# Completion signalling in the run-start compaction (DVE with SP) and an extra gate on ACT before the edge/expert chunk phase

A Trainium2 kernel in raw Bass, reviewed for correctness before it was run.

## The reference

~~~python
import numpy as np
import jax
import jax.numpy as jnp
def _softmax(x, axis=-1):
    return jax.nn.softmax(x, axis=axis)
def _gelu(x):
    return jax.nn.gelu(x, approximate=True)
def _silu(x):
    return jax.nn.silu(x)
def _sigmoid(x):
    return jax.nn.sigmoid(x)
def _layernorm(x, axis=-1, eps=1e-05):
    m = jnp.mean(x, axis=axis, keepdims=True)
    v = jnp.var(x, axis=axis, keepdims=True)
    return (x - m) / jnp.sqrt(v + eps)
def _scatter_add(tgt, idx, src, axis=0):
    return tgt.at[idx].add(src)
def _segment_sum(src, seg, n):
    return jax.ops.segment_sum(src, seg, n)
kernel_name = 'mk_metaformer_d1_conv_nchw256_r2_aac45d'
def setup_inputs(seed: int=0):
    np.random.seed(seed)
    _w = jnp.asarray
    def _rec_inputs():
        import jax
        import jax.numpy as jnp
        _gk = jax.random.key(seed)
        x = -0.000125 + 0.9999 * jax.random.normal(jax.random.fold_in(_gk, 1), (2, 128, 128, 128), jnp.float32)
        return x
    x = _rec_inputs()
    def _L0_conv_setup():
        import jax, jax.numpy as jnp
        import numpy as np
        B, C, H, W = (2, 128, 128, 128)
        NH = 8
        DK = C // NH
        WS = 8
        SS = 4
        L = WS * WS
        NW = H // WS * (W // WS)
        def _relative_position_index(ws):
            coords = np.stack(np.meshgrid(np.arange(ws), np.arange(ws), indexing='ij'))
            cf = coords.reshape(2, -1)
            rel = cf[:, :, None] - cf[:, None, :]
            rel = rel.transpose(1, 2, 0).astype(np.int64)
            rel[..., 0] += ws - 1
            rel[..., 1] += ws - 1
            rel[..., 0] *= 2 * ws - 1
            return rel.sum(-1)
        def _shift_attn_mask(h, w, ws, ss):
            img = np.zeros((h, w), dtype=np.float32)
            slices = (slice(0, -ws), slice(-ws, -ss), slice(-ss, None))
            cnt = 0
            for hs in slices:
                for wsl in slices:
                    img[hs, wsl] = cnt
                    cnt += 1
            m = img.reshape(h // ws, ws, w // ws, ws).transpose(0, 2, 1, 3).reshape(-1, ws * ws)
            diff = m[:, None, :] - m[:, :, None]
            return np.where(diff != 0, -100.0, 0.0).astype(np.float32)
        _REL_IDX = jnp.asarray(_relative_position_index(WS).reshape(-1))
        _ATTN_MASK = jnp.asarray(_shift_attn_mask(H, W, WS, SS))
        def _partition(t):
            t = t.reshape(B, C, H // WS, WS, W // WS, WS)
            t = t.transpose(0, 2, 4, 1, 3, 5)
            return t.reshape(B * NW, NH, DK, L)
        key = jax.random.key(seed)
        ks = jax.random.split(key, 5)
        return {'x': jax.random.normal(ks[0], (B, C, H, W), dtype=jnp.float32), 'Wq': jax.random.normal(ks[1], (C, C), dtype=jnp.float32) * 0.02, 'bq': jnp.zeros((C,), dtype=jnp.float32), 'Wkv': jax.random.normal(ks[2], (2 * C, C), dtype=jnp.float32) * 0.02, 'bkv': jnp.zeros((2 * C,), dtype=jnp.float32), 'Wproj': jax.random.normal(ks[3], (C, C), dtype=jnp.float32) * 0.02, 'bproj': jnp.zeros((C,), dtype=jnp.float32), 'bias_table': jax.random.normal(ks[4], ((2 * WS - 1) ** 2, NH), dtype=jnp.float32) * 0.02}
    _L0_conv_all = _L0_conv_setup()
    _L0_conv_in = {k: v for k, v in _L0_conv_all.items() if k in ('Wq', 'bq', 'Wkv', 'bkv', 'Wproj', 'bproj', 'bias_table')}
    del _L0_conv_all
    def _L0_ffn_setup():
        import jax, jax.numpy as jnp
        import numpy as np
        B, N, D = (16, 2048, 128)
        NUM_EXPERTS, TOP_K, HEADS = (4, 2, 4)
        N_EDGES = 524288
        LN_EPS = 1e-05
        def _layernorm(x, g, b):
            mu = x.mean(-1, keepdims=True)
            var = ((x - mu) ** 2).mean(-1, keepdims=True)
            return (x - mu) * jax.lax.rsqrt(var + LN_EPS) * g + b
        def _forward(x, edge_index, W_gat, att_src, att_dst, b_gat, ln_gamma, ln_beta, W1, b1, W2, b2):
            Bc, Nc, Dc = x.shape
            M = Bc * Nc
            x_flat = x.reshape(M, Dc)
            h = (x_flat @ W_gat).reshape(M, HEADS, NUM_EXPERTS)
            loops = jnp.arange(M, dtype=edge_index.dtype)
            src = jnp.concatenate([edge_index[0], loops])
            dst = jnp.concatenate([edge_index[1], loops])
            a_src = (h * att_src).sum(-1)
            a_dst = (h * att_dst).sum(-1)
            e = jax.nn.leaky_relu(a_src[src] + a_dst[dst], negative_slope=0.2)
            e_max = jax.ops.segment_max(e, dst, num_segments=M)
            ee = jnp.exp(e - e_max[dst])
            denom = jax.ops.segment_sum(ee, dst, num_segments=M)
            alpha = ee / (denom[dst] + 1e-16)
            msg = h[src] * alpha[:, :, None]
            agg = jax.ops.segment_sum(msg, dst, num_segments=M).reshape(M, HEADS * NUM_EXPERTS) + b_gat
            scores = _layernorm(agg, ln_gamma, ln_beta).reshape(M, HEADS, NUM_EXPERTS).mean(1)
            scores = scores.reshape(Bc, Nc, NUM_EXPERTS)
            topk_s, topk_i = jax.lax.top_k(scores, TOP_K)
            w = jax.nn.softmax(topk_s, axis=-1)
            out = jnp.zeros_like(x)
            for ei in range(NUM_EXPERTS):
                g = jnp.where(topk_i == ei, w, 0.0).sum(-1)
                hh = jax.nn.gelu(x @ W1[ei] + b1[ei], approximate=False)
                out = out + g[..., None] * (hh @ W2[ei] + b2[ei])
            return out
        key = jax.random.key(seed)
        ks = jax.random.split(key, 8)
        s = 0.05
        return {'x': jax.random.normal(ks[0], (B, N, D), jnp.float32), 'W_gat': jax.random.normal(ks[1], (D, HEADS * NUM_EXPERTS), jnp.float32) * s, 'att_src': jax.random.normal(ks[2], (HEADS, NUM_EXPERTS), jnp.float32) * s, 'att_dst': jax.random.normal(ks[3], (HEADS, NUM_EXPERTS), jnp.float32) * s, 'b_gat': jnp.zeros((HEADS * NUM_EXPERTS,), jnp.float32), 'ln_gamma': jnp.ones((HEADS * NUM_EXPERTS,), jnp.float32), 'ln_beta': jnp.zeros((HEADS * NUM_EXPERTS,), jnp.float32), 'W1': jax.random.normal(ks[4], (NUM_EXPERTS, D, 2 * D), jnp.float32) * s, 'b1': jnp.zeros((NUM_EXPERTS, 2 * D), jnp.float32), 'W2': jax.random.normal(ks[5], (NUM_EXPERTS, 2 * D, D), jnp.float32) * s, 'b2': jnp.zeros((NUM_EXPERTS, D), jnp.float32), 'edge_index': jax.random.randint(ks[6], (2, N_EDGES), 0, B * N, jnp.int32)}
    _L0_ffn_all = _L0_ffn_setup()
    _L0_ffn_in = {k: v for k, v in _L0_ffn_all.items() if k in ('W_gat', 'att_src', 'att_dst', 'b_gat', 'ln_gamma', 'ln_beta', 'W1', 'b1', 'W2', 'b2', 'edge_index')}
    del _L0_ffn_all
    return {'x': x, 'L0_conv_Wq': _L0_conv_in['Wq'], 'L0_conv_bq': _L0_conv_in['bq'], 'L0_conv_Wkv': _L0_conv_in['Wkv'], 'L0_conv_bkv': _L0_conv_in['bkv'], 'L0_conv_Wproj': _L0_conv_in['Wproj'], 'L0_conv_bproj': _L0_conv_in['bproj'], 'L0_conv_bias_table': _L0_conv_in['bias_table'], 'L0_ffn_W_gat': _L0_ffn_in['W_gat'], 'L0_ffn_att_src': _L0_ffn_in['att_src'], 'L0_ffn_att_dst': _L0_ffn_in['att_dst'], 'L0_ffn_b_gat': _L0_ffn_in['b_gat'], 'L0_ffn_ln_gamma': _L0_ffn_in['ln_gamma'], 'L0_ffn_ln_beta': _L0_ffn_in['ln_beta'], 'L0_ffn_W1': _L0_ffn_in['W1'], 'L0_ffn_b1': _L0_ffn_in['b1'], 'L0_ffn_W2': _L0_ffn_in['W2'], 'L0_ffn_b2': _L0_ffn_in['b2'], 'L0_ffn_edge_index': _L0_ffn_in['edge_index']}
def reference(x, L0_conv_Wq, L0_conv_bq, L0_conv_Wkv, L0_conv_bkv, L0_conv_Wproj, L0_conv_bproj, L0_conv_bias_table, L0_ffn_W_gat, L0_ffn_att_src, L0_ffn_att_dst, L0_ffn_b_gat, L0_ffn_ln_gamma, L0_ffn_ln_beta, L0_ffn_W1, L0_ffn_b1, L0_ffn_W2, L0_ffn_b2, L0_ffn_edge_index):
    import jax
    import jax.numpy as jnp
    def _L0_conv_ref(x, Wq, bq, Wkv, bkv, Wproj, bproj, bias_table):
        import jax, jax.numpy as jnp
        import numpy as np
        B, C, H, W = (2, 128, 128, 128)
        NH = 8
        DK = C // NH
        WS = 8
        SS = 4
        L = WS * WS
        NW = H // WS * (W // WS)
        def _relative_position_index(ws):
            coords = np.stack(np.meshgrid(np.arange(ws), np.arange(ws), indexing='ij'))
            cf = coords.reshape(2, -1)
            rel = cf[:, :, None] - cf[:, None, :]
            rel = rel.transpose(1, 2, 0).astype(np.int64)
            rel[..., 0] += ws - 1
            rel[..., 1] += ws - 1
            rel[..., 0] *= 2 * ws - 1
            return rel.sum(-1)
        def _shift_attn_mask(h, w, ws, ss):
            img = np.zeros((h, w), dtype=np.float32)
            slices = (slice(0, -ws), slice(-ws, -ss), slice(-ss, None))
            cnt = 0
            for hs in slices:
                for wsl in slices:
                    img[hs, wsl] = cnt
                    cnt += 1
            m = img.reshape(h // ws, ws, w // ws, ws).transpose(0, 2, 1, 3).reshape(-1, ws * ws)
            diff = m[:, None, :] - m[:, :, None]
            return np.where(diff != 0, -100.0, 0.0).astype(np.float32)
        _REL_IDX = jnp.asarray(_relative_position_index(WS).reshape(-1))
        _ATTN_MASK = jnp.asarray(_shift_attn_mask(H, W, WS, SS))
        def _partition(t):
            t = t.reshape(B, C, H // WS, WS, W // WS, WS)
            t = t.transpose(0, 2, 4, 1, 3, 5)
            return t.reshape(B * NW, NH, DK, L)
        q = jnp.einsum('oc,bchw->bohw', Wq, x) + bq[None, :, None, None]
        kv = jnp.einsum('oc,bchw->bohw', Wkv, x) + bkv[None, :, None, None]
        k, v = (kv[:, :C], kv[:, C:])
        q = jnp.roll(q, (-SS, -SS), axis=(2, 3))
        k = jnp.roll(k, (-SS, -SS), axis=(2, 3))
        v = jnp.roll(v, (-SS, -SS), axis=(2, 3))
        q, k, v = (_partition(q), _partition(k), _partition(v))
        attn = jnp.einsum('bhct,bhcs->bhts', q, k) * DK ** (-0.5)
        bias = bias_table[_REL_IDX].reshape(L, L, NH).transpose(2, 0, 1)
        attn = attn + bias[None]
        attn = attn.reshape(B, NW, NH, L, L) + _ATTN_MASK[None, :, None]
        attn = jax.nn.softmax(attn, axis=-1).reshape(B * NW, NH, L, L)
        out = jnp.einsum('bhts,bhcs->bhct', attn, v)
        out = out.reshape(B, H // WS, W // WS, C, WS, WS)
        out = out.transpose(0, 3, 1, 4, 2, 5).reshape(B, C, H, W)
        out = jnp.roll(out, (SS, SS), axis=(2, 3))
        out = jnp.einsum('oc,bchw->bohw', Wproj, out) + bproj[None, :, None, None]
        return out
    def _L0_ffn_ref(x, W_gat, att_src, att_dst, b_gat, ln_gamma, ln_beta, W1, b1, W2, b2, edge_index):
        import jax, jax.numpy as jnp
        import numpy as np
        B, N, D = (16, 2048, 128)
        NUM_EXPERTS, TOP_K, HEADS = (4, 2, 4)
        N_EDGES = 524288
        LN_EPS = 1e-05
        def _layernorm(x, g, b):
            mu = x.mean(-1, keepdims=True)
            var = ((x - mu) ** 2).mean(-1, keepdims=True)
            return (x - mu) * jax.lax.rsqrt(var + LN_EPS) * g + b
        def _forward(x, edge_index, W_gat, att_src, att_dst, b_gat, ln_gamma, ln_beta, W1, b1, W2, b2):
            Bc, Nc, Dc = x.shape
            M = Bc * Nc
            x_flat = x.reshape(M, Dc)
            h = (x_flat @ W_gat).reshape(M, HEADS, NUM_EXPERTS)
            loops = jnp.arange(M, dtype=edge_index.dtype)
            src = jnp.concatenate([edge_index[0], loops])
            dst = jnp.concatenate([edge_index[1], loops])
            a_src = (h * att_src).sum(-1)
            a_dst = (h * att_dst).sum(-1)
            e = jax.nn.leaky_relu(a_src[src] + a_dst[dst], negative_slope=0.2)
            e_max = jax.ops.segment_max(e, dst, num_segments=M)
            ee = jnp.exp(e - e_max[dst])
            denom = jax.ops.segment_sum(ee, dst, num_segments=M)
            alpha = ee / (denom[dst] + 1e-16)
            msg = h[src] * alpha[:, :, None]
            agg = jax.ops.segment_sum(msg, dst, num_segments=M).reshape(M, HEADS * NUM_EXPERTS) + b_gat
            scores = _layernorm(agg, ln_gamma, ln_beta).reshape(M, HEADS, NUM_EXPERTS).mean(1)
            scores = scores.reshape(Bc, Nc, NUM_EXPERTS)
            topk_s, topk_i = jax.lax.top_k(scores, TOP_K)
            w = jax.nn.softmax(topk_s, axis=-1)
            out = jnp.zeros_like(x)
            for ei in range(NUM_EXPERTS):
                g = jnp.where(topk_i == ei, w, 0.0).sum(-1)
                hh = jax.nn.gelu(x @ W1[ei] + b1[ei], approximate=False)
                out = out + g[..., None] * (hh @ W2[ei] + b2[ei])
            return out
        return _forward(x, edge_index, W_gat, att_src, att_dst, b_gat, ln_gamma, ln_beta, W1, b1, W2, b2)
    def _gn(v, G=32, eps=1e-05):
        B_, C_, H_, W_ = v.shape
        g = v.reshape(B_, G, C_ // G, H_, W_)
        m = jnp.mean(g, axis=(2, 3, 4), keepdims=True)
        s = jnp.var(g, axis=(2, 3, 4), keepdims=True)
        return ((g - m) / jnp.sqrt(s + eps)).reshape(v.shape)
    def _ln_c(v, eps=1e-06):
        m = jnp.mean(v, axis=1, keepdims=True)
        s = jnp.var(v, axis=1, keepdims=True)
        return (v - m) / jnp.sqrt(s + eps)
    def _ln_t(v, eps=1e-05):
        m = jnp.mean(v, axis=-1, keepdims=True)
        s = jnp.var(v, axis=-1, keepdims=True)
        return (v - m) / jnp.sqrt(s + eps)
    def _to_tokens(v):
        B_, C_, H_, W_ = v.shape
        return v.reshape(B_, C_, H_ * W_).transpose(0, 2, 1)
    def _from_tokens(t, like):
        B_, C_, H_, W_ = like.shape
        return t.transpose(0, 2, 1).reshape(B_, C_, H_, W_)
    x = x + _L0_conv_ref(_ln_c(x), L0_conv_Wq, L0_conv_bq, L0_conv_Wkv, L0_conv_bkv, L0_conv_Wproj, L0_conv_bproj, L0_conv_bias_table)
    t = _to_tokens(x)
    t = t + _L0_ffn_ref(_ln_t(t), L0_ffn_W_gat, L0_ffn_att_src, L0_ffn_att_dst, L0_ffn_b_gat, L0_ffn_ln_gamma, L0_ffn_ln_beta, L0_ffn_W1, L0_ffn_b1, L0_ffn_W2, L0_ffn_b2, L0_ffn_edge_index)
    x = _from_tokens(t, x)
    return x
_drawn_inputs = setup_inputs
def setup_inputs(seed=0):
    import zlib
    import numpy as np
    out = dict(_drawn_inputs(seed))
    spreads = {'L0_conv_bq': (0.0, 0.8),
     'L0_conv_bkv': (0.0, 0.1),
     'L0_conv_bproj': (0.0, 0.1),
     'L0_ffn_b_gat': (0.0, 0.1),
     'L0_ffn_ln_gamma': (1.0, 0.2),
     'L0_ffn_ln_beta': (0.0, 0.1),
     'L0_ffn_b1': (0.0, 0.1),
     'L0_ffn_b2': (0.0, 0.1)}
    factors = {'L0_conv_Wq': 8.0,
     'L0_conv_Wkv': 5.485,
     'L0_conv_bias_table': 26.543,
     'L0_ffn_att_dst': 11.813}
    for name, (base, spread) in spreads.items():
        noise = np.random.default_rng([zlib.crc32(name.encode()), seed]).standard_normal(out[name].shape)
        drawn = base * np.exp(spread * noise) if base else spread * noise
        out[name] = jnp.asarray(drawn.astype(out[name].dtype))
    for name, factor in factors.items():
        out[name] = (out[name] * factor).astype(out[name].dtype)
    return out
~~~

## The kernel before

This version failed with a data race:

~~~text
RaceCondition: Single-core race (core 0)
WRITE(scratch_i) without proper synchronization with prior op READ(scratch_i) which is DVE instruction #1394, but this WRITE is only synchronized with DVE instructions through #1376.
Prior Instruction I-2548 : DVE TensorScalarPtr wait:S[key_step]>=657 out=[dt.int32@key_b_set:[[4352, 128], [1, 4352]]] in=[dt.int32@key_a_set:[[4352, 128], [1, 4352]], 32767, dt.int32@scratch_i_set+4352:[[8704, 128], [1, 4352]]] op0=AluOpType.bitwise_and reverse0=False op1=AluOpType.bitwise_xor reverse1=False apply_transpose=False is_tensor_scalar_addr=False is_scalar_tensor_tensor=True is_tensor_tensor_scan=False negate_second_output=False  update:S[key_step]++1
Current Instruction I-10996 : ACT Activation wait:S[up_full]>=R[Activation_tmp_10993] out=[dt.float32@scratch_i_set+4352:[[8704, 128], [1, 512]]] in=[dt.float32@bank_set:[[4096, 128], [1, 512]], dt.float32@b1_s_set:[[8, 128], [1, 1]], 1, 0] func=ActivationFunctionType.Gelu  update:S[hidden]++1
~~~

Parts that the change does not touch are left out, as marked.

~~~python
from contextlib import ExitStack
import numpy as np
import concourse.bass as bass
from concourse import mybir
F32 = mybir.dt.float32
BF16 = mybir.dt.bfloat16
I32 = mybir.dt.int32
U32 = mybir.dt.uint32
ALU = mybir.AluOpType
ACT = mybir.ActivationFunctionType
AX = mybir.AxisListType.X
P = 128
C = 128
IMGS, H, W = 2, 128, 128
M = IMGS * H * W
NH, DK, WS, SS = 8, 16, 8, 4
L = WS * WS
NWIN = W // WS
STRIPS = IMGS * H // WS
STOK = WS * W
HTOK = STOK // 2
REL = (2 * WS - 1) ** 2
EDGES = 524288
EC = EDGES // P
TC = M // P
MERGED = EDGES + M
GH, NE = 4, 4
GC = GH * NE
ROW = GC + 2 * GH
FF = 256
SRC_BITS = 15
KEY_BASE = 256
U = 64
BIG = 1.0e30
LN_C_EPS, LN_T_EPS, DEN_EPS = 1e-6, 1e-5, 1e-16
CONST = {}
# ... lines 37 to 42 left out
CONST_COLS = _at
EMPTY_BITS = 20
def constants():
# ... lines 46 to 70 left out
    put("shift_mask", np.tile(masks.transpose(1, 0, 2).reshape(L, 4 * L), (2, 1)))
# ... lines 72 to 82 left out
N_LOADS = 18
ROUNDS = STRIPS + 2
GROUPS = 8
QUADS = 8
DEEP = 4
UNROLL = 3
USES = 10
FIRST_ALL = 2
FIRST_TURN = 8
LEVELS = 8
SLOTS = 4
SLOT_WEIGHT = (1.1, 1.0, 1.8, 2.0)
# ... lines 95 to 112 left out
OPEN = 4
# ... lines 114 to 121 left out
def program(nc, x, wq_t, bq, wkv_t, bkv, wproj_t, bproj, bias_table, w_gat, att_src, att_dst, b_gat, ln_gamma,
            ln_beta, w1, b1, w2, b2, edges, const, rel_hot, out):
    node_rows = nc.dram_tensor("node_rows", (M, ROW), F32, kind="Internal").ap()
    edge_rows = nc.dram_tensor("edge_rows", (MERGED, ROW), F32, kind="Internal").ap()
    x1_dram = nc.dram_tensor("x1_dram", (C, M), F32, kind="Internal").ap()
    xn_dram = nc.dram_tensor("xn_dram", (C, M), F32, kind="Internal").ap()
    line = nc.dram_tensor("line", (MERGED + EDGES,), I32, kind="Internal").ap()
    y_dram = nc.dram_tensor("y_dram", (M // P, P, NE * C), F32, kind="Internal").ap()
    with ExitStack() as ctx:
        scopes = [ctx]
        def sb(name, shape, dt=F32):
            return scopes[-1].enter_context(nc.sbuf_tensor(name, shape, dt))
        def sem(name):
            return ctx.enter_context(nc.semaphore(name))
        bank = ctx.enter_context(nc.psum_tensor("bank", [P, 8, 512], F32))
# ... lines 137 to 178 left out
        zeros_stored = sem("zeros_stored")
        dst_ready = sem("dst_ready")
        edges_met = sem("edges_met")
        ramp_loaded = sem("ramp_loaded")
        place_step = sem("place_step")
        moved_made = sem("moved_made")
        moved_stored = sem("moved_stored")
        moved_loaded = sem("moved_loaded")
# ... lines 187 to 277 left out
        idx = [sb(f"idx{b}", [P, U], I32) for b in range(2)]
        places = keys[0][:, :].bitcast(I32)
        moved = sb("moved", [P, EC + TC], I32)
        packed_i = sb("packed_i", [P, 2, P], I32)
        packed_f = sb("packed_f", [P, 2, P])
# ... lines 283 to 351 left out
        def dve_setup(d):
# ... lines 353 to 368 left out
            d.settle()
            e.sem_inc(setup_done, 1)
        def make_keys(d):
            e = d.eng
# ... lines 373 to 384 left out
            d.settle()
            e.sem_inc(keys_made, 1)
        def first_cross_step(d, level):
            e = d.eng
# ... lines 389 to 414 left out
        def ask_turn(d):
            d.settle()
            d.eng.sem_inc(turn_asked, 1)
        def sort_slot(d, t, q):
            e = d.eng
# ... lines 420 to 468 left out
        def finish_sort(d):
# ... lines 470 to 486 left out
            d.settle()
            e.sem_inc(sorted_, 1)
        def destinations(d):
            e = d.eng
# ... lines 491 to 496 left out
            d.settle()
            e.sem_inc(dst_ready, 1)
        def pass_over(e, semaphore, before, n):
            e.wait_ge(semaphore, before + OPEN)
            e.sem_inc(semaphore, n)
        def has(t):
            return 0 <= t < STRIPS, 0 <= t - 1 < STRIPS, 0 <= t - 2 < STRIPS
        def round_dve(e, t, d, own):
            _, has_n, has_c = has(t)
            par = (t - 2) % UNROLL
            def scores(g):
# ... lines 508 to 528 left out
                e.tensor_tensor(pr, pr, row_max[:, g].rearrange("p w h -> p (w h)").unsqueeze(2)
                                .broadcast_to([P, 32, L]), ALU.subtract).then_inc(centered, 1)
            def inverse_sum(g):
                if not has_n:
# ... lines 533 to 613 left out
        def round_pe(e, t, k, strips, loads, turns=0, across=None, back=None):
# ... lines 615 to 618 left out
            def skip(u):
                free(u)
                e.sem_inc(full[u % 2], 1)
                e.sem_inc(evac[u % 2], 1)
            def bk(u):
                return bank[:, 6 + u % 2, :]
# ... lines 625 to 840 left out
                for g in range(2):
                    wins = slice(8 * g, 8 * g + 8)
                    wait_full(e, t, 14 + 2 * g)
                    src = bank[:, 6, :].rearrange("p (w t) -> p w t", t=L)
                    e.activation(q2[:, wins, 0, :], src, ACT.Identity, bias=vec[:, 4:5], scale=con("even"))
                    e.activation(q2[:, wins, 1, :], src, ACT.Identity, bias=vec[:, 5:6],
                                 scale=con("odd")).then_inc(evac[0], 1)
                    wait_full(e, t, 15 + 2 * g)
                    src = bank[:, 7, :].rearrange("p (w t) -> p w t", t=L)
                    e.activation(k2[:, wins, 0, :], src, ACT.Identity, bias=vec[:, 7:8], scale=con("pair_even"))
                    e.activation(k2[:, wins, 1, :], src, ACT.Identity, bias=vec[:, 8:9],
                                 scale=con("pair_odd")).then_inc(evac[1], 1)
            exponentials(1)
            if across:
                turn_act(e, turns, False)
        def round_pool(e, t, k, strips):
            has_m, has_n, has_c = strips
            now, last = k, (k - 2) % UNROLL
            for j in range(2):
                if not has_m:
                    pass_over(e, xn_done, t * 4 + j, 1)
                    continue
                e.wait_ge(rstd_ready, t * 4 + j + 1 + OPEN)
                if not isinstance(t, int) or t > 0:
                    e.wait_ge(full[1], t * USES - (USES - 6) + OPEN)
                a = xc[0][:, j].rearrange("c (i w) -> c i w", w=W)
                s = rstd[0][:, j].rearrange("c (i w) -> c i w", w=W)
                o = xw[now][:, :, 4 * j:4 * j + 4, :].rearrange("c w i j -> c i w j")
                mid = slice(SS, SS + (NWIN - 1) * WS)
                e.tensor_tensor(o[:, :, 0:NWIN - 1, :], a[:, :, mid].rearrange("c i (w j) -> c i w j", j=WS),
                                s[:, :, mid].rearrange("c i (w j) -> c i w j", j=WS), ALU.mult)
                e.tensor_tensor(o[:, :, NWIN - 1, 0:SS], a[:, :, W - SS:W], s[:, :, W - SS:W], ALU.mult)
                e.tensor_tensor(o[:, :, NWIN - 1, SS:WS], a[:, :, 0:SS], s[:, :, 0:SS],
                                ALU.mult).then_inc(xn_done, 1)
            for j in range(2):
                if not has_c:
                    pass_over(e, xn_done, t * 4 + 2 + j, 1)
                    continue
                e.wait_ge(rstd_ready, t * 4 + 3 + j + OPEN)
                e.wait_ge(strip_saved, t - 3 + OPEN)
                e.tensor_tensor(x2[last][:, 4 * j:4 * j + 4, :].rearrange("c i w -> c (i w)"), xc[1][:, j],
                                rstd[1][:, j], ALU.mult).then_inc(xn_done, 1)
        EPIECE = EC // U
        PLACED = 46
        TPIECE = TC // U
        def piece_start(d, n):
            e = d.eng
            if n == 0:
                e.wait_ge(first_got, 32)
                d.step(e.memset(keep4[:, :, 0:1], 0.0))
                d.step(e.memset(mask4[:, :, 0:1], -BIG))
            d.settle()
            if n:
                e.wait_ge(rows_done, (EPIECE if n == 1 else EPIECE + TPIECE) + OPEN)
                d.step(e.tensor_copy(ends[:, n - 1, 0:20].rearrange("p (q o) -> p q o", o=1),
                                     sums[:, :, :, U:U + 1].rearrange("p q h o -> p (q h) o")))
                d.step(e.tensor_copy(ends[:, n - 1, 20:24].rearrange("p (q o) -> p q o", o=1),
                                     run_max[:, :, U:U + 1]))
                d.settle()
            if n < 2:
                d.step(e.tensor_copy(adst[:, :, U:U + 1], first[n][:, GC + GH:ROW].unsqueeze(2)))
                d.step(e.memset(run_max[:, :, U:U + 1], -BIG))
                d.step(e.memset(sums[:, :, :, U:U + 1], 0.0))
        DVE_C = 19
        PLACE_STEPS = 20
        PLACE_LAST = 2 * PLACE_STEPS + 2
        place_n = [0]
        def place_dve(e, c):
            def own(ins):
                place_n[0] += 1
                ins.then_inc(place_step, 1)
            def settle():
                e.wait_ge(place_step, place_n[0])
            if c == 0:
                e.wait_ge(edges_met, 16 * 3)
                for a, w, o in ((0, EC, 0), (EC + 1, TC, EC)):
                    own(e.tensor_tensor(places[:, o:o + w].bitcast(F32), dst_f[:, a + 1:a + 1 + w],
                                        dst_f[:, a:a + w], ALU.not_equal))
                return
            if c == 1:
                e.wait_ge(ramp_loaded, 16)
                for a, w, o in ((1, EC, 0), (EC + 2, TC, EC)):
                    own(e.tensor_tensor(moved[:, o:o + w].bitcast(F32), moved[:, o:o + w].bitcast(F32),
                                        dst_f[:, a:a + w], ALU.subtract))
                settle()
                own(e.tensor_tensor(places, places.bitcast(F32), moved[:, :].bitcast(F32), ALU.mult))
                return
            if c % 2 == 0 and c <= PLACE_LAST:
                k = c // 2 - 1
                if k:
                    e.wait_ge(moved_loaded, 16 * 2 * k)
                    own(e.tensor_tensor(places, places, moved[:, :], ALU.add))
                settle()
                if k == PLACE_STEPS:
                    e.sem_inc(places_done, 1)
                    return
                own(e.tensor_scalar(moved[:, :], places, k, 1, ALU.logical_shift_right, ALU.bitwise_and))
                settle()
                own(e.tensor_tensor(moved[:, :], moved[:, :], places, ALU.mult))
                settle()
                own(e.tensor_tensor(places, places, moved[:, :], ALU.subtract))
                e.sem_inc(moved_made, 1)
                return
            if c == PLACE_LAST + 2:
                e.wait_ge(packed_loaded, 16)
                e.tensor_copy(packed_f[:, :, :], packed_i[:, :, :]).then_inc(packed_ready, 1)
                return
            if c == PLACE_LAST + 3:
                e.wait_ge(packed_turned, 1)
                e.tensor_tensor(end_i[:, :], bank[:, 4, 0:256], con("next_base"), ALU.add).then_inc(ends_done, 1)
        def place_sp(e, c):
            if c % 2 == 0 and 2 <= c < PLACE_LAST:
                e.wait_ge(moved_made, c // 2)
                e.dma_start(line[0:EDGES].rearrange("(p f) -> p f", p=P), moved[:, 0:EC]).then_inc(moved_stored, 16)
                e.dma_start(line[EDGES:MERGED].rearrange("(p f) -> p f", p=P), moved[:, EC:]
                            ).then_inc(moved_stored, 16)
            elif c % 2 and 3 <= c < PLACE_LAST:
                k = c // 2 - 1
                e.wait_ge(moved_stored, 16 * 2 * (k + 1))
                by = 1 << k
                e.dma_start(moved[:, 0:EC], line[by:by + EDGES].rearrange("(p f) -> p f", p=P)
                            ).then_inc(moved_loaded, 16)
                e.dma_start(moved[:, EC:], line[EDGES + by:MERGED + by].rearrange("(p f) -> p f", p=P)
                            ).then_inc(moved_loaded, 16)
            elif c == PLACE_LAST:
                e.wait_ge(places_done, 1)
                e.dma_start(line[0:9 * EC].rearrange("(p f) -> p f", p=9), places[0:9, 0:EC]
                            ).then_inc(places_stored, 16)
            elif c == PLACE_LAST + 1:
                e.wait_ge(places_stored, 16)
                e.dma_start(packed_i[:, :, :], line[1:1 + M].rearrange("(a h l) -> h a l", h=P, l=P)
                            ).then_inc(packed_loaded, 16)
        def place_pe(e):
            e.wait_ge(packed_ready, 1)
            for a in range(2):
                t = e.transpose(bank[:, 4, P * a:P * a + P], packed_f[:, a, :], con("ident"))
            t.then_inc(packed_turned, 1)
        def chunk_dve(e, c, par, i, at, experts, places_at=None):
            base = c * DVE_C
            col, pad = at
            step = [0]
            def own(ins):
                step[0] += 1
                ins.then_inc(chunk_step, 1)
            def settle():
                e.wait_ge(chunk_step, base + step[0] + OPEN)
            if places_at is not None:
                place_dve(e, places_at)
            if experts:
                for t in range(4):
                    b = t % 2
                    e.wait_ge(y_full[b], c * 2 + t // 2 + 1 + OPEN)
                    e.wait_ge(y_saved, c - 1 + OPEN)
                    e.tensor_tensor(yt[par][:, t, :], bank[:, 2 + b, :],
                                    b2_s[:, :, :].rearrange("p e c -> p (e c)"), ALU.add).then_inc(y_evac[b], 1)
            now = dst_f[:, bass.ds(col + pad + 1, U)].unsqueeze(1).broadcast_to([P, GH, U])
            before = dst_f[:, bass.ds(col + pad, U)].unsqueeze(1).broadcast_to([P, GH, U])
            own(e.tensor_tensor(new4, now, before, ALU.not_equal))
            own(e.tensor_tensor(keep4[:, :, 1:], now, before, ALU.is_equal))
            settle()
            own(e.tensor_scalar(mask4[:, :, 1:], keep4[:, :, 1:], -1.0, BIG, ALU.add, ALU.mult))
            own(e.tensor_copy(adst_in[:, :, 0:1], adst[:, :, U:U + 1]))
            e.wait_ge(gathered[par], (i + 1) * (16 * U))
            g = gath[par][:, :, :].rearrange("p j r -> p r j")
            own(e.tensor_tensor(adst_in[:, :, 1:], new4, g[:, GC + GH:ROW], ALU.mult))
            settle()
            own(e.tensor_tensor_scan(flat(adst), flat(keep4), flat(adst_in), 0.0, ALU.mult, ALU.add))
            settle()
            own(e.tensor_tensor(logit[:, :, 1:], adst[:, :, 1:], g[:, GC:GC + GH], ALU.add))
            settle()
            own(e.scalar_tensor_tensor(leaky[:, :, 1:], logit[:, :, 1:], 0.2, logit[:, :, 1:], ALU.mult, ALU.max))
            own(e.tensor_copy(leaky[:, :, 0:1], run_max[:, :, U:U + 1]))
            e.wait_ge(rows_done, c + OPEN)
            settle()
            own(e.tensor_tensor_scan(flat(run_max), flat(mask4), flat(leaky), 0.0, ALU.add, ALU.max))
            settle()
            own(e.tensor_tensor(diff[:, 1, :, 1:], leaky[:, :, 1:], run_max[:, :, 1:], ALU.subtract))
            settle()
            own(e.tensor_tensor(fall, run_max[:, :, 0:U], mask4[:, :, 1:], ALU.add))
            settle()
            e.tensor_tensor(diff[:, 0, :, 1:], fall, run_max[:, :, 1:],
                            ALU.subtract).then_inc(diff_ready, 1)
            own(e.tensor_copy(weight[:, :, 0:1], sums[:, 0, :, U:U + 1]))
            own(e.tensor_copy(terms[:, :, :, 0:1], sums[:, 1:, :, U:U + 1]))
            e.wait_ge(weights_ready, c + 1 + OPEN)
            e.tensor_tensor(terms[:, :, :, 1:], weight_p[:, :, 1:].unsqueeze(1).broadcast_to([P, NE, GH, U]),
                            g[:, 0:GC].rearrange("p (h e) j -> p e h j", e=NE), ALU.mult).then_inc(edge_used, 1)
            e.wait_ge(edge_used, c + 1 + OPEN)
            settle()
            for q in range(1 + NE):
                data = flat(weight) if q == 0 else flat3(terms[:, q - 1])
                own(e.tensor_tensor_scan(flat3(sums[:, q]), flat(decay), data, 0.0, ALU.mult, ALU.add))
            settle()
            assert step[0] == DVE_C, step[0]
        def flat(t):
            return t[:, :, :].rearrange("p h j -> p (h j)")
        def flat3(a):
            return a.rearrange("p h j -> p (h j)")
        def chunk_pe(e, c, par, i):
            e.wait_ge(xm_loaded[par], (i + 1) * 16)
            for k in range(2 * NE):
                e.wait_ge(hidden, c * 8 + k - 1 + OPEN)
# ... lines 1043 to 1068 left out
        def chunk_pool(e, c, par, i, col):
            e.wait_ge(edge_used, c - 1 + OPEN)
            e.tensor_copy(idx[par][:, :], keys[1][:, bass.ds(col, U)].bitcast(I32)).then_inc(idx_ready, 1)
            e.wait_ge(idx_ready, c + 1 + OPEN)
            e.sem_inc(idx_taken, 1)
            for j in range(U):
                e.indirect_dma_start(gath[par][:, j, :], None, node_rows,
# ... lines 1076 to 1089 left out
        def dve_join(d):
# ... lines 1091 to 1100 left out
            d.settle()
            e.sem_inc(chain_ready, 1)
            e.wait_ge(chain_turned, 1)
            d.step(e.tensor_copy(chain[:, :, 1:].rearrange("q k (n p) -> q n k p", n=2),
# ... lines 1105 to 1115 left out
            d.step(e.tensor_tensor(ck[:, 3, 1:], ck[:, 2, 0:256], mask, ALU.add))
            d.step(e.tensor_tensor(ck[:, 4, 1:], big, ck[:, 2, 1:], ALU.subtract))
            d.settle()
            d.step(e.tensor_tensor(ck[:, 3, 1:], ck[:, 3, 1:], ck[:, 2, 1:], ALU.subtract))
            d.settle()
            e.sem_inc(chain_diff, 1)
            e.wait_ge(chain_exp, 1)
            d.step(e.tensor_tensor(ck[:, 4, 1:], ck[:, 4, 1:], den, ALU.mult))
# ... lines 1124 to 1130 left out
            d.settle()
            e.sem_inc(chain_ready, 1)
            e.wait_ge(chain_turned, 2)
            d.step(e.tensor_copy(carry[:, :, :, :].rearrange("p n k q -> p (n k q)"), bank[:, 2, 0:80]))
# ... lines 1135 to 1139 left out
            d.settle()
            d.step(e.tensor_tensor(own_d, rmax, new, ALU.subtract))
            d.step(e.tensor_tensor(in_d, rin, new, ALU.subtract))
            d.settle()
            e.sem_inc(chain_diff, 1)
            e.wait_ge(chain_exp, 2)
            sm = at_run[:, :, 0:20].rearrange("p n (q h) -> p n q h", h=GH)
# ... lines 1147 to 1152 left out
            d.settle()
            e.sem_inc(runs_joined, 1)
        def pe_join(e):
            e.wait_ge(chain_ready, 1)
# ... lines 1157 to 1184 left out
        DVE_D = 21
        gate_n = [0]
        def gates_dve(e, g, par, got_count, part):
# ... lines 1188 to 1197 left out
            if part == 0:
# ... lines 1199 to 1213 left out
                settle()
                own(e.tensor_tensor(sc[:, 1], sc[:, 0], each(s1[:, 1], wide), ALU.subtract))
                settle()
                own(e.tensor_tensor(sc[:, 2], sc[:, 1], sc[:, 1], ALU.mult))
                settle()
                e.tensor_reduce(s1[:, 2], sc[:, 2], AX, ALU.add).then_inc(gate_asks, 1)
            elif part == 1:
# ... lines 1221 to 1231 left out
                settle()
                e.tensor_tensor(s4[:, 3], s4[:, 2], each(s1[:, 5], nar), ALU.subtract).then_inc(gate_asks2, 1)
                mine = each(s4[:, 2], [P, 32, NE, NE])
                other = s4[:, 2].unsqueeze(2).broadcast_to([P, 32, NE, NE])
# ... lines 1236 to 1317 left out
        def group_pool(e, g, par, i):
            e.wait_ge(gates_ready, g - 1 + OPEN)
            e.tensor_copy(idx_d[par][:, :], end_i[:, bass.ds(g * 32, 32)]).then_inc(idx_d_ready, 1)
            e.wait_ge(idx_d_ready, g + 1 + OPEN)
            e.sem_inc(idx_taken, 1)
            for j in range(32):
                e.indirect_dma_start(got[par][:, j, :], None, edge_rows,
                                     bass.IndirectOffsetOnAxis(ap=idx_d[par][:, j:j + 1].bitcast(U32), axis=0)
                                     ).then_inc(got_landed[par], 16)
        @block.vector
        def _(e):
            for t in (biased, centered, probs_ready, chunk_step, diff_ready, edge_used, *y_evac, gate_step, gates_ready, diag_dve, fin_ready,
                      gate_asks, gate_asks2, turn_asked, node_done):
                e.sem_inc(t, OPEN)
            d = Done(e, key_step)
            own = Done(e, dve_own)
            e.wait_ge(loaded, 16 * N_LOADS)
            make_keys(d)
            sort_slot(d, 0, 0)
            dve_setup(d)
            for t in range(ROUNDS):
                round_dve(e, t, d, own)
            finish_sort(d)
            destinations(d)
            j = Done(e, join_step)
            e.wait_ge(strip_saved, STRIPS + OPEN)
            e.memset(moved[:, 0:EC], 0).then_inc(line_cleared, 1)
            dve_run_rows(j)
            piece_start(j, 0)
            for c in range(PLACED):
                chunk_dve(e, c, c % 2, c // 2, (c * U, 0), True, c)
            with e.Fori(PLACED // 2, EPIECE // 2) as i:
                for par in range(2):
                    chunk_dve(e, i * 2 + par, par, i, ((i * 2 + par) * U, 0), True)
            piece_start(j, 1)
            with e.Fori(EPIECE // 2, (EPIECE + TPIECE) // 2) as i:
                for par in range(2):
                    chunk_dve(e, i * 2 + par, par, i, ((i * 2 + par) * U, 1), False)
            piece_start(j, 2)
            dve_join(j)
            for part in range(3):
                gates_dve(e, 0, 0, 1, part)
            e.wait_ge(gates_ready, 1 + OPEN)
            for k in range(2):
                diagonals_dve(e, 0, 0, k)
            with e.Fori(0, GROUPS // 2 - 1) as i:
                for par in range(2):
                    group_dve(e, i * 2 + par, par, i, True)
            for g in range(GROUPS - 2, GROUPS):
                group_dve(e, g, g % 2, g // 2, g < GROUPS - 1)
        @block.tensor
        def _(e):
            for t in (*full, s_full, *pt_full, turned, up_full, *y_full, mixed):
                e.sem_inc(t, OPEN)
            pe_setup(e)
            for t in range(FIRST_ALL):
                if t == 1:
                    e.wait_ge(setup_done, 1)
                round_pe(e, t, t, has(t), 1)
            with e.Fori(0, (FIRST_TURN - FIRST_ALL) // UNROLL) as i:
                for k in range(FIRST_ALL, FIRST_ALL + UNROLL):
                    round_pe(e, i * UNROLL + k, k % UNROLL, (True,) * 3, i + k // UNROLL + 1)
            with e.Fori(0, LEVELS // 2) as i:
                for level in range(2):
                    turns = i * 4 + 2 * level
                    for k, keyed in enumerate((dict(across=key(0)), dict(back=key(1 - level)), {})):
                        t = FIRST_TURN + UNROLL * level + k
                        round_pe(e, i * (2 * UNROLL) + t, t % UNROLL, (True,) * 3, i * 2 + t // UNROLL + 1,
                                 turns + k, **keyed)
            for t in range(STRIPS, ROUNDS):
                round_pe(e, t, t % UNROLL, has(t), None, 2 * LEVELS)
            turn_tail_pe(e, t)
            e.wait_ge(experts_loaded, 16 * 5)
            with e.Fori(0, PLACED // 2) as i:
                for par in range(2):
                    chunk_pe(e, i * 2 + par, par, i)
            place_pe(e)
            with e.Fori(PLACED // 2, EPIECE // 2) as i:
                for par in range(2):
                    chunk_pe(e, i * 2 + par, par, i)
            pe_join(e)
            with e.Fori(0, GROUPS) as g:
                group_pe(e, g)
        @block.scalar
        def _(e):
            for t in (*evac, exp_ready, *pt_evac, rstd_ready, turned_copy, hidden, weights_ready, rows_done,
                      gate_std, gate_exp, diag_act):
                e.sem_inc(t, OPEN)
            e.preload_act_table_set("natural_log_exp_and_others")
            e.wait_ge(setup_done, 1)
            for t in range(FIRST_ALL):
                if t == 1:
                    e.wait_ge(vb_zero, 1)
                round_act(e, t, has(t))
            with e.Fori(FIRST_ALL, FIRST_TURN) as t:
                round_act(e, t, (True,) * 3)
            with e.Fori(0, LEVELS) as i:
                t = i * UNROLL + FIRST_TURN
                round_act(e, t, (True,) * 3, i * 2, across=True)
                round_act(e, t + 1, (True,) * 3, i * 2 + 1, back=True)
                round_act(e, t + 2, (True,) * 3)
            for t in range(STRIPS, ROUNDS):
                round_act(e, t, has(t))
            turn_tail_act(e)
            e.wait_ge(strip_saved, STRIPS + OPEN)
            e.wait_ge(experts_loaded, 16 * 5)
            with e.Fori(0, EPIECE // 2) as i:
                for par in range(2):
                    chunk_act(e, i * 2 + par, par, i, True)
            with e.Fori(EPIECE // 2, (EPIECE + TPIECE) // 2) as i:
                for par in range(2):
                    chunk_act(e, i * 2 + par, par, i, False)
            e.preload_act_table_set("natural_log_exp_and_others")
            act_join(e)
            for part in range(2):
                gates_act(e, 0, part)
            e.wait_ge(gates_ready, 1 + OPEN)
            for k in range(2):
                diagonals_act(e, 0, 0, k)
            with e.Fori(0, GROUPS // 2 - 1) as i:
                for par in range(2):
                    group_act(e, i * 2 + par, par, True)
            for g in range(GROUPS - 2, GROUPS):
                group_act(e, g, g % 2, g < GROUPS - 1)
        @block.gpsimd
        def _(e):
            for t in (xn_done, idx_ready, idx_d_ready):
                e.sem_inc(t, OPEN)
            e.iota(loops_i[:, 0], [[-P, 32], [-EC, 8]], base=M - 1 + (KEY_BASE), channel_multiplier=-1
                   ).then_inc(self_loops, 1)
            e.wait_ge(vec_sums, 2)
            e.memset(vb[:, :, :, :, :], 0.0).then_inc(vb_zero, 1)
            for t in range(FIRST_ALL):
                round_pool(e, t, t, has(t))
            with e.Fori(0, (STRIPS - FIRST_ALL) // UNROLL) as i:
                for k in range(FIRST_ALL, FIRST_ALL + UNROLL):
                    round_pool(e, i * UNROLL + k, k % UNROLL, (True,) * 3)
            for t in range(STRIPS, ROUNDS):
                round_pool(e, t, t % UNROLL, has(t))
            e.wait_ge(strip_saved, STRIPS + OPEN)
            e.wait_ge(sorted_, 1)
            for n in range(2):
                e.indirect_dma_start(first[n][:, :], None, node_rows, bass.IndirectOffsetOnAxis(
                    ap=first_row_i[:, n:n + 1].bitcast(U32), axis=0)).then_inc(first_got, 16)
            with e.Fori(0, (EPIECE + TPIECE) // 2) as i:
                for par in range(2):
                    chunk_pool(e, i * 2 + par, par, i, (i * 2 + par) * U)
            pool_join(e)
            with e.Fori(0, GROUPS // 2) as i:
                for par in range(2):
                    group_pool(e, i * 2 + par, par, i)
        @block.sync
        def _(e):
            for t in (strip_saved, y_saved, rows_saved, fin_saved):
                e.sem_inc(t, OPEN)
            rest = REL - P
            loads = (
                (cst[:, :], const[:, 0:CONST_COLS]),
                (hot[:, 0, :], rel_hot[0:P, :]), (hot[0:rest, 1, :], rel_hot[P:REL, :]),
                (table_s[:, 0, :], bias_table[0:P, :]), (table_s[0:rest, 1, :], bias_table[P:REL, :]),
                (wq_s[:, :], wq_t), (wkv_s[:, :], wkv_t), (wproj_s[:, :], wproj_t),
                (vec[:, 0:1], bq.unsqueeze(1)), (vec[:, 1:2], bkv[0:C].unsqueeze(1)),
                (vec[:, 2:3], bkv[C:2 * C].unsqueeze(1)), (vec[:, 3:4], bproj.unsqueeze(1)),
                (wgat_s[:, :], w_gat),
                (att_s[:, 0:GC], att_src.rearrange("a b -> (a b)").partition_broadcast(P)),
                (att_s[:, GC:2 * GC], att_dst.rearrange("a b -> (a b)").partition_broadcast(P)),
                (gate_s[:, 0:GC], b_gat.partition_broadcast(P)),
                (gate_s[:, GC:2 * GC], ln_gamma.partition_broadcast(P)),
                (gate_s[:, 2 * GC:3 * GC], ln_beta.partition_broadcast(P)),
            )
            assert len(loads) == N_LOADS
            for dst, src in loads:
                e.dma_start(dst, src).then_inc(loaded, 16)
            for n in range(2):
                e.dma_start(edge_i[:, n, :], edges[n].rearrange("(p f) -> p f", p=P)).then_inc(edges_loaded, 16)
            xv = x.rearrange("b c h w -> c b (h w)")
            ov = out.rearrange("b c h w -> c b (h w)")
            nodes = node_rows.rearrange("(n p) r -> p n r", p=P)
            def row_of(s, j):
                r = s % 16
                return s // 16, (r * WS + SS if j == 0 else ((r + 1) % 16) * WS)
            def load_strip(s, par):
                for j in range(2):
                    img, row = row_of(s, j)
                    src = xv[:, bass.ds(img, 1), bass.ds(row * W, HTOK)] if not isinstance(s, int) else \
                        xv[:, img:img + 1, row * W:row * W + HTOK]
                    e.dma_start(xt[par][:, 4 * j:4 * j + 4, :].rearrange("c i w -> c (i w)"),
                                src.rearrange("c b t -> c (b t)")).then_inc(x_loaded[par], 16)
            def finish_strip(s, par, stores, more):
                t = s + 2
                wait_evac(e, t, 6)
                wait_evac(e, t, 7)
                if more:
                    load_strip(s + UNROLL, par)
                e.wait_ge(xn_done, t * 4 + 4 + OPEN)
                e.wait_ge(node_done, t * 2 + 2 + OPEN)
                for j in range(2):
                    img, row = row_of(s, j)
                    n = img * H + row
                    rws = slice(4 * j, 4 * j + 4)
                    at = bass.ds(n * W, HTOK)
                    e.dma_start(x1_dram[:, at], x1[par][:, rws, :].rearrange("c i w -> c (i w)")
                                ).then_inc(strip_stored[par], 16)
                    e.dma_start(xn_dram[:, at], x2[par][:, rws, :].rearrange("c i w -> c (i w)")
                                ).then_inc(strip_stored[par], 16)
                    e.dma_start(nodes[:, bass.ds(n, 4), :], node[par][:, rws, :]).then_inc(strip_stored[par], 16)
                e.wait_ge(strip_stored[par], stores * 96)
                e.sem_inc(strip_saved, 1)
            e.wait_ge(keys_made, 1)
            for s in range(UNROLL):
# ... lines 1528 to 1544 left out
            def chunk_sp(c, par, i, piece, col, experts, more):
# ... lines 1546 to 1555 left out
                if experts:
                    e.wait_ge(y_stored, (c + 1) * 16)
                    e.sem_inc(y_saved, 1)
                e.wait_ge(rows_stored, (c + 1) * 16)
                e.sem_inc(rows_saved, 1)
            load_tokens(0, 0)
            load_tokens(1, 1)
            e.wait_ge(dst_ready, 1)
            e.dma_start(dst_f[1:P, 0:1], dst_f[0:P - 1, EC:EC + 1]).then_inc(edges_met, 16)
            e.dma_start(dst_f[1:P, EC + 1:EC + 2], dst_f[0:P - 1, EC + TC + 1:]).then_inc(edges_met, 16)
            e.dma_start(dst_f[0:1, EC + 1:EC + 2], dst_f[P - 1:P, EC:EC + 1]).then_inc(edges_met, 16)
            e.wait_ge(line_cleared, 1)
            e.dma_start(line[MERGED:].rearrange("(p f) -> p f", p=P), moved[:, 0:EC]).then_inc(zeros_stored, 16)
            e.wait_ge(zeros_stored, 16)
            e.dma_start(moved[:, :].bitcast(F32), const[:, CONST_COLS:]).then_inc(ramp_loaded, 16)
            for c in range(PLACED):
                place_sp(e, c)
# ... lines 1573 to 1594 left out
            with e.Fori(0, GROUPS * QUADS // DEEP - 1) as q:
                for b in range(DEEP):
                    store_quad(q * DEEP + b, b)
                    load_quad(q * DEEP + b + DEEP, b)
                    e.wait_ge(out_stored[b], (q + 1) * 16)
                    e.sem_inc(fin_saved, 1)
            for b in range(DEEP):
                store_quad(GROUPS * QUADS - DEEP + b, b)
                e.wait_ge(out_stored[b], GROUPS * QUADS // DEEP * 16)
def kernel(**inputs):
# ... lines 1605 to 1631 left out
    for name, value in laid.items():
        a = np.ascontiguousarray(value)
        arrays[f"in_{name}"] = a
        args.append(nc.dram_tensor(f"in_{name}", a.shape, mybir.dt.from_np(a.dtype), kind="ExternalInput").ap())
    args.append(nc.dram_tensor("out", (IMGS, C, H, W), F32, kind="ExternalOutput").ap())
# ... lines 1637 to 1640 left out
~~~

## The change

The edit removes the reported race in which the Gelu output, laid over the sort's `scratch_i`, could be written while DVE still read that buffer. ACT now waits for `dst_ready`, which DVE raises after the sort and `destinations` have settled. The edit also attaches `moved_made` to the subtraction that last reads `moved`, so SP's reload of `moved` cannot start before that read is done.

~~~diff
--- before.py
+++ after.py
@@ -937,10 +937,9 @@
                 own(e.tensor_scalar(moved[:, :], places, k, 1, ALU.logical_shift_right, ALU.bitwise_and))
                 settle()
                 own(e.tensor_tensor(moved[:, :], moved[:, :], places, ALU.mult))
                 settle()
-                own(e.tensor_tensor(places, places, moved[:, :], ALU.subtract))
-                e.sem_inc(moved_made, 1)
+                e.tensor_tensor(places, places, moved[:, :], ALU.subtract).then_inc(moved_made, 1)
                 return
             if c == PLACE_LAST + 2:
                 e.wait_ge(packed_loaded, 16)
                 e.tensor_copy(packed_f[:, :, :], packed_i[:, :, :]).then_inc(packed_ready, 1)
@@ -1420,8 +1419,9 @@
                 round_act(e, t, has(t))
             turn_tail_act(e)
             e.wait_ge(strip_saved, STRIPS + OPEN)
             e.wait_ge(experts_loaded, 16 * 5)
+            e.wait_ge(dst_ready, 1)
             with e.Fori(0, EPIECE // 2) as i:
                 for par in range(2):
                     chunk_act(e, i * 2 + par, par, i, True)
             with e.Fori(EPIECE // 2, (EPIECE + TPIECE) // 2) as i:
~~~

## The check

The check is the build for the chip, then a run in the instruction-level simulator with its race detector on. The run must end, and the outputs must be finite and agree with the reference within bounds. The ways it can end:

A. it passes
B. a data race: two accesses to the same memory (SBUF, PSUM or DRAM) that nothing orders, a PSUM bank conflict among them
C. a semaphore race: a wait that different increments can meet, or an increment or clear that is not ordered with a wait and can change what the wait sees
D. deadlock or hang: instructions wait on each other for ever, whether the build finds the cycle, the simulator stops, or the run times out
E. NaN or inf turns up in an output or on the way
F. wrong values: finite, but they differ from the reference by more than the check allows
G. a read of memory that was never written or still holds another tile's data, or an access out of bounds
H. the build refuses the kernel: no space, an operand or instruction that the hardware rules do not allow, or a check of the builder such as low-precision accumulation
I. the chip stops the program with an error

## The review, before the run

**ACT against the sort scratch.** The reported reader is a `key_step` instruction of the sort tail. `destinations` ends with `d.settle()` and then `e.sem_inc(dst_ready, 1)`, and `d` counts `key_step`. ACT's new `e.wait_ge(dst_ready, 1)` stands before the first `chunk_act`, so the Gelu writes follow that read. It adds no cycle, because `turn_tail_act` comes before it and DVE reaches `destinations` without the chunk phase.

**`moved`.** SP stores it after `e.wait_ge(moved_made, c // 2)` and reloads it after `moved_stored` reaches 32(k+1). The subtraction now carries `then_inc(moved_made, 1)`, so its read of `moved` finishes before SP's reload. The preceding multiply was settled, so the stored bytes are final.

**`places`.** The subtraction no longer counts in `place_step`. The next access is the add at c+2, behind `e.wait_ge(moved_loaded, 16 * 2 * k)`. The chain subtract, `moved_made`, store, `moved_stored`, load, `moved_loaded` orders it.

**Counts.** Even c from 2 to 40 gives 20 increments of `moved_made`, and the last wait is for 20. The loads run at odd c from 3 to 41, which gives 640 on `moved_loaded`, and c = 42 waits for 16·2·20 = 640. `places_done` follows a settle.

**DRAM `line`.** The largest shift is 2^19 = EDGES, and `MERGED + by` then equals the tensor's length. The tail is zeroed and `zeros_stored` is awaited. Each store follows the previous loads through `moved_loaded` and `moved_made`.

**Numerics.** Displacements are at most 2^19, exact in fp32. Moving the low bit first compacts monotone displacements without collision. Storing 9·4096 = 36864 words covers `line[1:1+M]`.

**`chunk_step`.** Nineteen `own` calls match `DVE_C = 19`.

**The end of the placement, c = 44 and 45: least trust.** `PLACE_LAST` is 42.
- At c = 44 DVE raises `packed_ready`.
- At c = 45 `place_dve` executes `e.wait_ge(packed_turned, 1)`. That call is at the head of `chunk_dve(45)`, before the loop that waits on `y_full` and raises `y_evac`.
- `packed_turned` is raised only in `place_pe`. PE calls it after `with e.Fori(0, PLACED // 2)`, that is, after all of chunks 0 to 45.

PE therefore has to finish chunk 45 while DVE has evacuated nothing of chunk 45. DVE's evacuation shows the bank use: four tiles t, `b = t % 2`, each a full bank `bank[:, 2 + b, :]` of 512 fp32. The wait is `y_full[b] >= c * 2 + t // 2 + 1 + OPEN`, so each of the two banks is filled twice per chunk.

PE's third fill in chunk 45 (t = 2, bank 2) needs tile 0 of that chunk evacuated. That is 2·45 + 1 = 91 evacuations of bank 2, plus OPEN. DVE has completed 90, from chunks 0 to 44. It is stopped on `packed_turned`, and PE is stopped on `y_evac[0]` before it can reach `place_pe`. Nothing else raises either semaphore, so this is a cycle.

PE's own `y_evac` wait is in omitted lines. Without it, the second fill would overwrite a bank DVE has not read, which would be a PSUM race. The `y_full` counts leave no room for one fill per chunk, and the visible PE stream goes from the last chunk into `pe_join` with no trailing output pass. Skewed production of y therefore looks excluded.

**What might fail earlier.** The previous run stopped at a Gelu that was ordered with little of the sort tail, so most chunk-phase overlays have not been exercised in this form. Another omitted alias of sort memory could still race before c = 45. `load_tokens` also precedes SP's `dst_ready` wait. The first up-matmul needs that load, though, so a conflict there would probably have been reported before the Gelu. The first 45 placement steps show no cycle, because SP's `place_sp(c)` depends only on earlier chunks and on DVE's placement work for the same c.

Chances: A 5%, B 14%, C 2%, D 72%, E 1%, F 3%, G 2%, H 1%, I 0%.

Forecast: D

## The result

The version deadlocked.

~~~text
DeadlockException: Deadlock detected!
simulate(): machine quiescent with 44 timeline(s) still parked — deadlock:
  core 0 I-11066: parked on SemWait { wait: SyncWait { sync_type: semaphore, id: 165, ant_name: Some("diff_ready"), wait_mode: sem_ge_reg, wait_value: None, wait_reg: Some("Activation_tmp_11063") }, receive_overhead_ns: 8 }
  core 0 I-11067: parked on DeviceAcquire { device: Engine { engine: Activation, component: WAIT_STAGE }, role: OTHER, parts: DeviceParts { mask: 65535, mode: 0 } }
  core 0 I-11068: parked on DeviceAcquire { device: Engine { engine: Activation, component: WAIT_STAGE }, role: OTHER, parts: DeviceParts { mask: 65535, mode: 0 } }
  core 0 I-13369: parked on SemWait { wait: SyncWait { sync_type: semaphore, id: 155, ant_name: Some("y_evac0"), wait_mode: sem_ge_imm, wait_value: Some(96), wait_reg: None }, receive_overhead_ns: 0 }
  core 0 I-13818: parked on DeviceAcquire { device: Engine { engine: Activation, component: WAIT_STAGE }, role: OTHER, parts: DeviceParts { mask: 65535, mode: 0 } }
  core 0 I-13832: parked on SemWait { wait: SyncWait { sync_type: semaphore, id: 167, ant_name: Some("edge_used"), wait_mode: sem_ge_reg, wait_value: None, wait_reg: Some("Pool_tmp_11884") }, receive_overhead_ns: 8 }
  core 0 I-4866: parked on SemWait { wait: SyncWait { sync_type: semaphore, id: 151, ant_name: Some("packed_turned"), wait_mode: sem_ge_imm, wait_value: Some(1), wait_reg: None }, receive_overhead_ns: 7 }
  core 0 I-4868: parked on DeviceAcquire { device: Engine { engine: DVE, component: WAIT_STAGE }, role: OTHER, parts: DeviceParts { mask: 65535, mode: 0 } }
  core 0 I-9804: parked on DeviceAcquire { device: Engine { engine: PE, component: WAIT_STAGE }, role: OTHER, parts: DeviceParts { mask: 65535, mode: 0 } }
  core 0 I-9804: parked on SemWait { wait: SyncWait { sync_type: semaphore, id: 155, ant_name: Some("y_evac0"), wait_mode: sem_ge_reg, wait_value: None, wait_reg: Some("PE_tmp_9801") }, receive_overhead_ns: 29 }
  core 0 I-9805: parked on DeviceAcquire { device: Engine { engine: PE, component: WAIT_STAGE }, role: OTHER, parts: DeviceParts { mask: 65535, mode: 0 } }
  core 0 I-9806: parked on DeviceAcquire { device: Engine { engine: PE, component: WAIT_STAGE }, role: OTHER, parts: DeviceParts { mask: 65535, mode: 0 } }
  core 0 I-9807: parked on DeviceAcquire { device: Engine { engine: PE, component: WAIT_STAGE }, role: OTHER, parts: DeviceParts { mask: 65535, mode: 0 } }
  core 0 I-9808: parked on DeviceAcquire { device: Engine { engine: PE, component: WAIT_STAGE }, role: OTHER, parts: DeviceParts { mask: 65535, mode: 0 } }
[cut]
~~~

## The repair

A later version passed the same check. Against the failing version:

~~~diff
--- before.py
+++ after.py
@@ -875,19 +875,19 @@
             for j in range(2):
                 if not has_c:
                     pass_over(e, xn_done, t * 4 + 2 + j, 1)
                     continue
                 e.wait_ge(rstd_ready, t * 4 + 3 + j + OPEN)
                 e.wait_ge(strip_saved, t - 3 + OPEN)
                 e.tensor_tensor(x2[last][:, 4 * j:4 * j + 4, :].rearrange("c i w -> c (i w)"), xc[1][:, j],
                                 rstd[1][:, j], ALU.mult).then_inc(xn_done, 1)
         EPIECE = EC // U
-        PLACED = 46
+        PLACED = 48
         TPIECE = TC // U
         def piece_start(d, n):
             e = d.eng
             if n == 0:
                 e.wait_ge(first_got, 32)
                 d.step(e.memset(keep4[:, :, 0:1], 0.0))
                 d.step(e.memset(mask4[:, :, 0:1], -BIG))
             d.settle()
             if n:
@@ -938,19 +938,19 @@
                 settle()
                 own(e.tensor_tensor(moved[:, :], moved[:, :], places, ALU.mult))
                 settle()
                 e.tensor_tensor(places, places, moved[:, :], ALU.subtract).then_inc(moved_made, 1)
                 return
             if c == PLACE_LAST + 2:
                 e.wait_ge(packed_loaded, 16)
                 e.tensor_copy(packed_f[:, :, :], packed_i[:, :, :]).then_inc(packed_ready, 1)
                 return
-            if c == PLACE_LAST + 3:
+            if c == PLACE_LAST + 4:
                 e.wait_ge(packed_turned, 1)
                 e.tensor_tensor(end_i[:, :], bank[:, 4, 0:256], con("next_base"), ALU.add).then_inc(ends_done, 1)
         def place_sp(e, c):
             if c % 2 == 0 and 2 <= c < PLACE_LAST:
                 e.wait_ge(moved_made, c // 2)
                 e.dma_start(line[0:EDGES].rearrange("(p f) -> p f", p=P), moved[:, 0:EC]).then_inc(moved_stored, 16)
                 e.dma_start(line[EDGES:MERGED].rearrange("(p f) -> p f", p=P), moved[:, EC:]
                             ).then_inc(moved_stored, 16)
             elif c % 2 and 3 <= c < PLACE_LAST:
@@ -1381,23 +1381,23 @@
                     turns = i * 4 + 2 * level
                     for k, keyed in enumerate((dict(across=key(0)), dict(back=key(1 - level)), {})):
                         t = FIRST_TURN + UNROLL * level + k
                         round_pe(e, i * (2 * UNROLL) + t, t % UNROLL, (True,) * 3, i * 2 + t // UNROLL + 1,
                                  turns + k, **keyed)
             for t in range(STRIPS, ROUNDS):
                 round_pe(e, t, t % UNROLL, has(t), None, 2 * LEVELS)
             turn_tail_pe(e, t)
             e.wait_ge(experts_loaded, 16 * 5)
-            with e.Fori(0, PLACED // 2) as i:
+            with e.Fori(0, PLACED // 2 - 1) as i:
                 for par in range(2):
                     chunk_pe(e, i * 2 + par, par, i)
             place_pe(e)
-            with e.Fori(PLACED // 2, EPIECE // 2) as i:
+            with e.Fori(PLACED // 2 - 1, EPIECE // 2) as i:
                 for par in range(2):
                     chunk_pe(e, i * 2 + par, par, i)
             pe_join(e)
             with e.Fori(0, GROUPS) as g:
                 group_pe(e, g)
         @block.scalar
         def _(e):
             for t in (*evac, exp_ready, *pt_evac, rstd_ready, turned_copy, hidden, weights_ready, rows_done,
                       gate_std, gate_exp, diag_act):
~~~

## Which parts matter

Each of these was run through the same check:

- only the part of the repair at lines 884 to 884 (from `PLACED = 46`) of the failing version: deadlocked, as before
- only the part of the repair at lines 947 to 947 (from `if c == PLACE_LAST + 3:`) of the failing version: deadlocked, as before
- only the part of the repair at lines 1390 to 1390 (from `with e.Fori(0, PLACED // 2) as i:`) of the failing version: deadlocked, as before
- only the part of the repair at lines 1394 to 1394 (from `with e.Fori(PLACED // 2, EPIECE // 2) as i:`) of the failing version: deadlocked, as before
- the repair without its part at lines 884 to 884 (from `PLACED = 46`) of the failing version: deadlocked, as before
- the repair without its part at lines 947 to 947 (from `if c == PLACE_LAST + 3:`) of the failing version: deadlocked, as before

## Why

The fault lies in lines that the change leaves alone. It is the place of one DVE wait in `place_dve` against the place of `place_pe` in the PE stream.

**Code order on DVE.** The loop `for c in range(PLACED):` with `PLACED = 46` unrolls c = 0 to 45. `chunk_dve` calls `place_dve(e, places_at)` before its `if experts:` loop, which is the code that raises `y_evac`. `PLACE_LAST` is 42, so `if c == PLACE_LAST + 3:` is true at c = 45. There DVE executes `e.wait_ge(packed_turned, 1)` before it evacuates anything of chunk 45.

**Code order on PE.** `with e.Fori(0, PLACED // 2) as i:` makes 23 trips of two chunks, which are chunks 0 to 45. `place_pe(e)` stands after that loop, and its second transpose is the one increment of `packed_turned`.

**Who waits for whom.** DVE waits for a transpose that PE issues after all of chunk 45. PE, still inside the loop, waits for evacuations that DVE issues after its wait. DVE evacuates each of the two y banks twice per chunk, so it has done 2·45 = 90 per bank. With `OPEN = 4`, `y_evac0` stands at 94.

**The tool's list agrees.** I-4866 is parked on `packed_turned` at 1. I-9804 is parked on `y_evac0` through a PE register. Another wait needs `y_evac0` at 96 = 4 + 2·46, which is exactly the end of chunk 45. The ACT wait on `diff_ready` and the Pool wait on `edge_used` need DVE work that lies behind the stopped instruction.

**The repair.** Line 947 is the cure: it moves the wait to c = 46, so `chunk_dve(45)` drains the y banks and PE can reach `place_pe`. It removes the cycle rather than hiding it. The other lines support it:
- `PLACED = 48` makes the unrolled loop reach c = 46 and keeps the count even.
- The two PE lines take one trip off. 48 // 2 - 1 = 23, so `place_pe` stays after chunk 45, where it was.

**The runs of parts.**
- The repair without line 947 keeps PE as it was and DVE waiting at c = 45, and it deadlocked. `PLACED = 48` alone puts `place_pe` after chunk 47, and it deadlocked too. So did line 1394 alone, which leaves the first PE loop and the DVE wait untouched.
- Line 947 alone, and the repair without line 884, have `PLACED = 46`. c = 46 is then never unrolled, so `end_i` is not computed and `ends_done` is not raised there. Both deadlocked. Presumably a waiter on `ends_done` in omitted lines parks; their messages are not printed.
- Line 1390 alone drops chunks 44 and 45 from PE. The next chunk is 46, and its first wait on `hidden`, after the one on `xm_loaded`, asks for 46·8 - 1 = 367 above `OPEN`. At eight per chunk only 352 would have been raised.

The two PE lines together at `PLACED = 46` would put `place_pe` after chunk 43 and break the cycle by code order; not run. Leaving out either PE line from the full repair is also not run.

**The change under review.** The `dst_ready` wait and the moved `moved_made` increment both remain in the passing version and have no part in the deadlock. The version before holds the same wait and the same PE loop, but its run stopped at a race. Whether it would have hung later is not run.

The evidence does not settle which fill of chunk 45 PE was stopped at, because its wait is in omitted lines and the register value is not printed.

## On a chip

Yes, it would hang on a chip. By the code, each engine waits for an increment that the other issues only later in its own stream. The Trainium skill, "Trainium Architecture — The Big Picture", describes engines with separate instruction streams joined only by semaphores, and "Debugging Trainium Hangs" lists unsatisfiable semaphore waits as a cause of hangs.

## The review in hindsight

The review forecast D and named the pair that deadlocked. The deciding step was to turn the offset into a chunk number and hold it against the PE loop: at c = 45 DVE waits on `packed_turned`, while "PE calls it after `with e.Fori(0, PLACED // 2)`, that is, after all of chunks 0 to 45."

It then checked where in chunk 45 DVE stops, "at the head of `chunk_dve(45)`, before the loop that waits on `y_full` and raises `y_evac`". That turns a late handshake into a cycle. Had the wait stood after the evacuation loop, the same numbers would not have closed it.

The count of 90 evacuations done and 91 needed agrees with the parked wait for 96, which is `OPEN` plus the 92 that end chunk 45. The review also said that PE's own `y_evac` wait was out of sight and argued that without it the second fill would overwrite a bank DVE had not read; the `y_full` counts served to exclude one fill per chunk. The tool confirmed that the wait exists: PE is parked on `y_evac0`.

It also cleared the two edited places, and both are still in the passing version. No real flaw shows.

## What to carry to other kernels

When one engine's stream is unrolled and another's is a loop with a call after it, write down for each handshake the trip in which the waiter stands and the trips that the signaller must finish first. If the signaller must first finish the waiter's own trip or a later one, see whether the waiter still owes work of those trips, such as freeing a PSUM bank. When a constant sets both an unroll length and another engine's loop bound, changing it can move both sides: here `PLACED = 48` alone deadlocked. After a race is repaired, trace the phases behind it anew, since the earlier run may have stopped before them.
